# A change to a kernel

A Trainium2 kernel in raw Bass. Each change is traced through the code before it is run; then its result is given, and at the end why.

## The inputs

The reference program's inputs, by name, type and shape:

~~~text
x: float32 [64, 32, 256]
ctx_512: float32 [64, 257, 64]
L0_xattn_Wq: float32 [256, 256]
L0_xattn_Wkv_expand: float32 [512, 64]
L0_xattn_Wout: float32 [256, 256]
L0_attn_g_norm: float32 [256]
L0_attn_Wq: float32 [256, 2048]
L0_attn_Wkv: float32 [256, 256]
L0_attn_Wout: float32 [2048, 256]
L0_attn_g_out: float32 [256]
L0_ffn_Wr: float32 [16, 256]
L0_ffn_br: float32 [16]
L0_ffn_W1: float32 [1024, 256]
L0_ffn_W2: float32 [256, 1024]
L1_xattn_Wq: float32 [2048, 256]
L1_xattn_w_kc_q: float32 [16, 128, 192]
L1_xattn_w_kc_kv: float32 [16, 128, 64]
L1_xattn_W_qr: float32 [16, 192, 64]
L1_xattn_W_kr: float32 [16, 64, 64]
L1_xattn_Wo: float32 [256, 2048]
L1_attn_Wq: float32 [16, 256, 16]
L1_attn_bq: float32 [16, 16]
L1_attn_Wk: float32 [4, 256, 16]
L1_attn_bk: float32 [4, 16]
L1_attn_Wv: float32 [4, 256, 16]
L1_attn_bv: float32 [4, 16]
L1_ffn_router_w: float32 [256, 8]
L1_ffn_gate_w: float32 [8, 256, 512]
L1_ffn_up_w: float32 [8, 256, 512]
L1_ffn_down_w: float32 [8, 512, 256]
~~~

## The kernel

This version passes the check below. Parts that the changes do not touch are left out, as marked.

~~~python
import concourse.bass as bass
from concourse import mybir
from contextlib import ExitStack
F32 = mybir.dt.float32
BF16 = mybir.dt.bfloat16
I32 = mybir.dt.int32
U32 = mybir.dt.uint32
ALU = mybir.AluOpType
ACT = mybir.ActivationFunctionType
X_AXIS = mybir.AxisListType.X
P = 128
BATCH, SEQ, DIM = 64, 32, 256
KEYS, CTX = 257, 64
TOKENS = BATCH * SEQ
TILES = TOKENS // P
TB = P // SEQ
KC = DIM // P
HEADS = 16
HD = DIM // HEADS
GROUPS = 4
PER = HEADS // GROUPS
DH = 128
LN_EPS = 1e-5
MASKED = -1e30
C_IDENT = 0
C_QMASK = 128
C_RMASK = 132
C_CAUSAL = 136
# ... lines 29 to 42 left out
class Link:
    def __init__(self, engine, semaphore, per):
        self.engine, self.semaphore, self.per = engine, semaphore, per
    def tile(self, t):
        self.base, self.made = t * self.per, 0
    def __call__(self, instruction):
        self.made += 1
        assert self.made <= self.per
        instruction.then_inc(self.semaphore, 1)
        self.engine.wait_ge(self.semaphore, self.base + self.made)
    def end(self):
        assert self.made == self.per, (self.made, self.per)
def run_steps(engine, step, first, last, full_from, full_to, unroll=2, tiles=TILES):
# ... lines 56 to 67 left out
class Moments:
# ... lines 69 to 79 left out
    def roots(self, engine, semaphore, eps, scale=1.0):
        link = Link(engine, semaphore, Root.LINKS + 5)
# ... lines 82 to 86 left out
        link(self.nc.vector.tensor_scalar(self.work[:, 0:TILES], self.moments[:, :, 1], scale, eps, ALU.mult, ALU.add))
        self.factors = self.root(link)
        link.end()
    def apply(self, t, x, out):
        return self.nc.vector.tensor_scalar(out, x, row(self.moments, t)[:, 0:1], self.factors[:, bass.ds(t, 1)],
                                            ALU.subtract, ALU.mult)
class RowNorm:
# ... lines 94 to 102 left out
    def __call__(self, link, x, out):
# ... lines 104 to 109 left out
        return nc.vector.tensor_scalar(out, x, self.moments[:, 0:1], rstd, ALU.subtract, ALU.mult)
class Root:
# ... lines 112 to 117 left out
    def __call__(self, link):
        v = self.nc.vector
        link(v.tensor_scalar(self.guess.bitcast(I32), self.v.bitcast(I32), 1, None, ALU.logical_shift_right))
        link(v.tensor_scalar(self.y0.bitcast(I32), self.guess.bitcast(I32), -1.0, float(self.MAGIC), ALU.mult, ALU.add))
        for y, three, out in ((self.y0, 3.0, self.y1), (self.y1, 12.0, self.y2)):
            self.square(link, y)
            link(v.scalar_tensor_tensor(out=out, in0=self.a, scalar=three, in1=y, op0=ALU.subtract, op1=ALU.mult))
        self.square(link, self.y2)
        link(v.tensor_scalar(self.b, self.a, -0.5 / 16 ** 3, 1.5 / 16, ALU.mult, ALU.add))
        link(v.tensor_tensor(self.y3, self.y2, self.b, ALU.mult))
        return self.y3
    def square(self, link, y):
        v = self.nc.vector
        if self.n == 1:
            link(v.scalar_tensor_tensor(out=self.a, in0=y, scalar=self.v, in1=y, op0=ALU.mult, op1=ALU.mult))
        else:
            link(v.tensor_tensor(self.b, y, self.v, ALU.mult))
            link(v.tensor_tensor(self.a, self.b, y, ALU.mult))
def wait_count(engine, semaphore, count):
    if not isinstance(count, int) or count > 0:
        engine.wait_ge(semaphore, count)
def small_attention(nc, name, scope, moments, x_sb, consts, ident, ident16, causal16, loaded, cross, w, ctx32=None, beside=None, background=None):
    sb, pb, sem = scope(name)
    kin = CTX if cross else P
    kchunks = 1 if cross else KC
# ... lines 143 to 151 stand in the diff
    probsT = sb("probsT", [P, HEADS * SEQ])
    top = sb("top", [P, HEADS])
# ... lines 154 to 169 stand in the diff
        @block.tensor
        def _(pe):
            for s, n in loaded:
                pe.wait_ge(s, n)
            def turn(t):
                pe.wait_ge(xn_ready, t + 1)
                for c in range(KC):
                    last = nc.tensor.transpose(ps_T[:, c * P:(c + 1) * P], xn[:, c * P:(c + 1) * P], ident)
                last.then_inc(turned, 1)
            def keys_queries(t):
                pe.wait_ge(xnT_ready, t + 1)
                for m in range(KC):
                    for c in range(kchunks):
                        nc.tensor.matmul(ps_k[:, m * P:(m + 1) * P], w["k"][:, c, m * P:(m + 1) * P],
                                         srcT[:, c, :, 0, :], start=(c == 0), stop=(c == kchunks - 1))
                for m in range(KC):
                    for c in range(KC):
                        last = nc.tensor.matmul(ps_q[:, m * P:(m + 1) * P], w["q"][:, c, m * P:(m + 1) * P],
                                                xnT[:, c, :], start=(c == 0), stop=(c == KC - 1))
                last.then_inc(qk_made, 1)
            def values(t, half):
                wait_count(pe, v_ready, 2 * t + half)
                for n in range(2):
                    b = 2 * half + n
                    for c in range(kchunks):
# ... lines 195 to 221 stand in the diff
                    half = slice(64 * p, 64 * p + 64)
                    for b in range(TB):
                        at = ((p * KC + m) * TB + b) * SEQ
                        last = nc.tensor.matmul(ps_o[half, m * P + b * SEQ:m * P + (b + 1) * SEQ],
                                                v_blocks[u][:, b * GROUPS + g, :, :].rearrange("p h d -> p (h d)"),
                                                probsT[:, at:at + SEQ], start=True, stop=True)
                last.then_inc(o_made, 1)
            def finish(t):
                pe.wait_ge(oT_ready, t + 1)
                for c in range(KC):
                    if cross:
                        last = nc.tensor.matmul(ps_out[:, 0:DIM], oT[:, c, :], w["o"][:, c, :], start=(c == 0), stop=(c == KC - 1))
                    else:
                        last = nc.tensor.transpose(ps_out[:, c * P:(c + 1) * P], oT[:, c, :], ident)
# ... lines 236 to 260 stand in the diff
        if beside:
            block.gpsimd(beside)
        @block.scalar
        def _(act):
# ... lines 265 to 271 stand in the diff
                else:
                    for c in range(KC):
# ... lines 274 to 286 stand in the diff
                if half == 0:
                    wait_count(act, o_made, t - 1)
                for r in range(PER):
                    src = ps_v[:, :].rearrange("p (b n) -> p b n", b=2)[:, :, 0:vw]
                    if cross:
                        src = src.rearrange("p b (g r d) -> p b g r d", g=GROUPS, r=PER)[:, :, :, r, :]
                    else:
                        src = src.rearrange("p b (g d) -> p b g d", g=GROUPS)
# ... lines 295 to 300 stand in the diff
                if cross:
                    nc.scalar.copy(oT[:, :, :], o_view).then_inc(oT_ready, 1)
                else:
                    for m in range(KC):
                        last = nc.scalar.activation(oT[:, m, :], o_view[:, m, :], ACT.Identity, bias=w["bv"][:, m:m + 1])
                    last.then_inc(oT_ready, 1)
            def exponentials(t):
                act.wait_ge(shifted_ready, t + 1)
                nc.scalar.activation(exps[:, :, :], shifted[:, :, :], ACT.Exp).then_inc(exps_ready, 1)
# ... lines 310 to 317 stand in the diff
                    values_out(i + 1, 1 - u, 0)
# ... lines 319 to 334 stand in the diff
                    mask = consts[:, C_QMASK:C_QMASK + PER]
# ... lines 336 to 386 stand in the diff
    out_norm = RowNorm(nc, sb, "out_norm", consts, EPS_LN)
    xn = sb("xn", [P, DIM])
    xnT = [sb(f"xnT{u}", [P, KC, P]) for u in range(2)]
    xn4T = sb("xn4T", [P, KC, TB, 4, SEQ])
    qT = sb("qT", [P, GROUPS, TB, PER, SEQ])
    qT_squared = sb("qT_squared", [P, GROUPS, TB, PER, SEQ])
    k_squared = sb("k_squared", [P, DH])
    k_work = sb("k_work", [P, 8])
    k_sum = sb("k_sum", [P, 1])
    k_root = Root(nc, k_work)
    k_norm = sb("k_norm", [P, DH])
    kT = [sb(f"kT{u}", [P, P]) for u in range(2)]
    v4 = [sb(f"v4{u}", [P, TB, DH]) for u in range(2)]
    q_work = sb("q_work", [P, 8 * HEADS])
    q_root = Root(nc, q_work, HEADS)
    scaled = sb("scaled", [P, HEADS, SEQ])
    exps = sb("exps", [P, HEADS, SEQ])
    probs = sb("probs", [P, HEADS * SEQ])
    probsT = sb("probsT", [P, GROUPS, TB, SEQ])
    total = sb("total", [P, HEADS])
    inverse = sb("inverse", [P, HEADS])
    oT = sb("oT", [P, PER, GROUPS, P])
    out_normed = sb("out_normed", [P, DIM])
    out_scaled = sb("out_scaled", [P, DIM])
    ps_T, ps_k, ps_v = pb("ps_T"), pb("ps_k"), pb("ps_v")
    ps_q = [pb("ps_q0"), pb("ps_q1")]
    ps_scores, ps_o, ps_out = pb("ps_scores"), pb("ps_o"), pb("ps_out")
    ps_norms = ps_T[:, DIM:DIM + HEADS]
    ps_kT = ps_k[:, DH:DH + P]
    names = ("xn_ready turned xnT_ready k_made k_sum_ready k_normed k_turned kT_ready v_made v_ready q_made q_ready "
             "squares_ready scores_made scaled_ready exps_ready probs_ready o_made oT_ready out_made x_ready "
             "dve_roots dve_k dve_q dve_tail dve_out").split()
    s = {n: sem(n) for n in names}
    with nc.Block() as block:
        @block.tensor
        def _(pe):
            for semaphore, n in loaded:
                pe.wait_ge(semaphore, n)
            def queries(t, u, g):
                if g == 0:
                    pe.wait_ge(s["xnT_ready"], t + 1)
                wait_count(pe, s["q_ready"], 4 * t + g - 1)
                for h in range(PER):
                    head = PER * g + h
                    for c in range(KC):
                        last = nc.tensor.matmul(ps_q[g % 2][:, h * P:(h + 1) * P], wq[:, c, head * DH:(head + 1) * DH],
                                                xnT[u][:, c, :], start=(c == 0), stop=(c == KC - 1))
                last.then_inc(s["q_made"], 1)
            def turn(t):
                pe.wait_ge(s["xn_ready"], t + 1)
                wait_count(pe, s["scaled_ready"], t - 1)
                for c in range(KC):
                    last = nc.tensor.transpose(ps_T[:, c * P:(c + 1) * P], xn[:, c * P:(c + 1) * P], ident)
                last.then_inc(s["turned"], 1)
# ... lines 441 to 446 left out
            def turn_keys(t):
                pe.wait_ge(s["k_normed"], t + 1)
                nc.tensor.transpose(ps_kT, k_norm[:, :], ident).then_inc(s["k_turned"], 1)
# ... lines 450 to 456 left out
            def scores(t, u, g, more):
                if g == 0:
                    pe.wait_ge(s["kT_ready"], t + 1)
                    wait_count(pe, s["scaled_ready"], t)
                    if more:
                        pe.wait_ge(s["xnT_ready"], t + 2)
                pe.wait_ge(s["squares_ready"], 4 * t + g + 1)
                for b in range(TB):
                    at = g * TB + b
                    nc.tensor.matmul(ps_scores[:, at * SEQ:(at + 1) * SEQ], qT[:, g, b, :, :].rearrange("p h q -> p (h q)"),
                                     kT[u][:, b * SEQ:(b + 1) * SEQ], start=True, stop=True)
                    last = nc.tensor.matmul(ps_norms[:, at:at + 1], qT_squared[:, g, b, :, :].rearrange("p h q -> p (h q)"),
                                            ones, start=True, stop=True)
                last.then_inc(s["scores_made"], 1)
            def weigh(t, u, r):
                if r == 0:
                    pe.wait_ge(s["v_ready"], t + 1)
                    pe.wait_ge(s["probs_ready"], t + 1)
                wait_count(pe, s["oT_ready"], 4 * t + r)
                rows = slice(SEQ * r, SEQ * (r + 1))
# ... lines 477 to 479 left out
                last.then_inc(s["o_made"], 1)
# ... lines 481 to 510 left out
        def _(act):
            for semaphore, n in loaded:
                act.wait_ge(semaphore, n)
            def queries_out(t, g):
                act.wait_ge(s["q_made"], 4 * t + g + 1)
                nc.scalar.copy(qT[:, g, :, :, :].rearrange("p b h q -> p h b q"),
                               ps_q[g % 2][:, :].rearrange("p (h b q) -> p h b q", h=PER, b=TB)).then_inc(s["q_ready"], 1)
# ... lines 518 to 524 left out
            def key_sums(t):
                act.wait_ge(s["k_made"], t + 1)
                nc.scalar.activation(k_squared[:, :], ps_k[:, 0:DH], ACT.Square, accum_out=k_sum[:, :]).then_inc(s["k_sum_ready"], 1)
            def keys_out(t, u):
                act.wait_ge(s["k_turned"], t + 1)
                nc.scalar.copy(kT[u][:, :], ps_kT).then_inc(s["kT_ready"], 1)
            def outputs_out(t, r):
                act.wait_ge(s["o_made"], 4 * t + r + 1)
                nc.scalar.copy(oT[:, r, :, :], ps_o[:, :].rearrange("p (g t) -> p g t", g=GROUPS)).then_inc(s["oT_ready"], 1)
            def values_out(t, u):
                act.wait_ge(s["v_made"], t + 1)
                nc.scalar.copy(v4[u][:, :, :], ps_v[:, :].rearrange("p (b d) -> p b d", b=TB)).then_inc(s["v_ready"], 1)
            def exponentials(t):
                act.wait_ge(s["scaled_ready"], t + 1)
                nc.scalar.activation(exps[:, :, :], scaled[:, :, :], ACT.Exp).then_inc(s["exps_ready"], 1)
# ... lines 540 to 556 left out
        def _(pool):
            def step(i, u, live):
                for g in range(GROUPS):
                    if live(0):
                        pool.wait_ge(s["q_ready"], 4 * i + g + 1)
                        flat = qT[:, g, :, :, :].rearrange("p b h q -> p (b h q)")
                        nc.gpsimd.tensor_tensor(qT_squared[:, g, :, :, :].rearrange("p b h q -> p (b h q)"), flat, flat,
                                                ALU.mult).then_inc(s["squares_ready"], 1)
            run_steps(pool, step, 0, TILES - 1, 0, TILES - 1, 1)
        @block.vector
        def _(dve):
# ... lines 568 to 575 left out
            def normalise_keys(t):
# ... lines 577 to 581 left out
                nc.vector.tensor_scalar(k_norm[:, :], ps_k[:, 0:DH], rstd, 256.0, ALU.mult, ALU.mult).then_inc(s["k_normed"], 1)
            def softmax_head(t):
                dve.wait_ge(s["scores_made"], 4 * t + 4)
                q_link.tile(t)
                q_link(nc.vector.tensor_scalar(q_work[:, 0:HEADS], ps_norms, 256.0, eps_l2, ALU.mult, ALU.add))
                rstd = q_root(q_link)
                nc.vector.tensor_tensor(scaled[:, :, :], ps_scores[:, :].rearrange("p (h k) -> p h k", h=HEADS),
                                        rstd.unsqueeze(2).to_broadcast([P, HEADS, SEQ]), ALU.mult).then_inc(s["scaled_ready"], 1)
                q_link.end()
            def softmax_tail(t):
                dve.wait_ge(s["exps_ready"], t + 1)
                tail.tile(t)
                tail(nc.vector.reduce_sum(total[:, :], exps[:, :, :], axis=X_AXIS))
                tail(nc.vector.reciprocal(inverse[:, :], total[:, :]))
                tail(nc.vector.tensor_tensor(probs[:, :].rearrange("p (h k) -> p h k", h=HEADS), exps[:, :, :],
                                             inverse[:, :].unsqueeze(2).to_broadcast([P, HEADS, SEQ]), ALU.mult))
                nc.vector.transpose(probsT[:, :, :, :].rearrange("p g b q -> p (g b q)"), probs[:, :]).then_inc(s["probs_ready"], 1)
                tail.end()
# ... lines 600 to 620 left out
def block_routed_ffn(nc, name, scope, moments, x_sb, consts, ident, loaded, wr, br, w1, w2, sel16, background=None):
    sb, pb, sem = scope(name)
    blocks, top_k, chunks = 16, 4, 8
    xn = sb("xn", [P, DIM])
    xnT = sb("xnT", [P, KC, P])
# ... lines 626 to 631 left out
    mask = sb("mask", [P, blocks])
# ... lines 633 to 635 left out
    ps_T, ps_router, ps_out = pb("ps_T"), pb("ps_router"), pb("ps_out")
# ... lines 637 to 640 left out
    s = {n: sem(n) for n in names}
    with nc.Block() as block:
# ... lines 643 to 645 left out
        def _(pe):
            for semaphore, n in loaded:
                pe.wait_ge(semaphore, n)
            def turn(t):
                pe.wait_ge(s["xn_ready"], t + 1)
                for c in range(KC):
                    last = nc.tensor.transpose(ps_T[:, c * P:(c + 1) * P], xn[:, c * P:(c + 1) * P], ident)
                last.then_inc(s["turned"], 1)
# ... lines 654 to 658 left out
            def turn_mask(t):
                pe.wait_ge(s["mask_ready"], t + 1)
                nc.tensor.transpose(ps_router[0:blocks, P:2 * P], mask[:, :], ident).then_inc(s["mask_turned"], 1)
            def up(t):
                for half in range(2):
                    wait_count(pe, s["h_ready"], 2 * t + half - 1)
# ... lines 665 to 697 left out
        def _(act):
            def maskT_out(t):
                act.wait_ge(s["mask_turned"], t + 1)
                nc.scalar.copy(maskT[:, :], ps_router[0:blocks, P:2 * P]).then_inc(s["maskT_ready"], 1)
            def gelu(t, u):
                for half in range(2):
                    act.wait_ge(s["h_made"], 2 * t + half + 1)
# ... lines 705 to 707 left out
            def turned_out(t):
                act.wait_ge(s["turned"], t + 1)
                nc.scalar.copy(xnT[:, :, :], ps_T[:, 0:DIM].rearrange("p (c t) -> p c t", c=KC)).then_inc(s["xnT_ready"], 1)
# ... lines 711 to 719 left out
        def _(dve):
# ... lines 721 to 727 left out
            def choose(t):
# ... lines 729 to 739 left out
                nc.vector.tensor_scalar(mask[:, :], rank[:, :], float(top_k), None, ALU.is_lt).then_inc(s["mask_ready"], 1)
                router.end()
            def apply_mask(t, u):
                dve.wait_ge(s["h_ready"], 2 * t + 2)
                dve.wait_ge(s["spread"], t + 1)
                nc.vector.tensor_tensor(masked[u][:, :, :].rearrange("p f t -> p (f t)"), ps_mask[:, :],
                                        hidden[u][:, :, :].rearrange("p f t -> p (f t)"), ALU.mult).then_inc(s["masked_ready"], 1)
# ... lines 747 to 763 left out
def fold_weights(nc, name, scope, consts, ident, loaded, raw, a_w, b_w, lastT, last_roped, diag):
    sb, pb, sem = scope(name)
    half = HEADS // 2
# ... lines 767 to 776 left out
    s = {n: sem(n) for n in names}
    with nc.Block() as block:
        @block.gpsimd
        def _(pool):
# ... lines 781 to 788 left out
            nc.gpsimd.tensor_tensor(last_cos[:, :], kv[:, :], cos, ALU.mult).then_inc(s["last_products"], 1)
            nc.gpsimd.tensor_tensor(last_sin[:, low], kv[:, high], sin[:, low], ALU.mult).then_inc(s["last_products"], 1)
            nc.gpsimd.tensor_tensor(last_sin[:, high], kv[:, low], sin[:, high], ALU.mult).then_inc(s["last_products"], 1)
# ... lines 792 to 800 left out
        def _(pe):
# ... lines 802 to 840 left out
            nc.tensor.transpose(ps_last[:, 0:BATCH], last_twice[:, :, :].rearrange("b n d -> b (n d)"),
                                ident[0:BATCH, 0:BATCH]).then_inc(s["last_turned"], 1)
# ... lines 843 to 860 left out
        def _(act):
# ... lines 862 to 866 left out
            nc.scalar.copy(lastT[:, :], ps_last[:, 0:BATCH]).then_inc(s["last_out"], 1)
def latent_attention(nc, name, scope, moments, x_sb, consts, ident, ctx_d, last_roped, a_w, b_w, lastT, diag, background=None):
    sb, pb, sem = scope(name)
# ... lines 870 to 872 left out
    xnT = sb("xnT", [P, KC, P])
# ... lines 874 to 878 left out
    kT = [sb(f"kT{u}", [P, TB, KEYS]) for u in range(2)]
    exps = [sb(f"exps{u}", [P, blocks, KEYS]) for u in range(2)]
    top = sb("top", [P, blocks])
    total = [sb(f"total{u}", [P, blocks]) for u in range(2)]
    inverse = [sb(f"inverse{u}", [P, blocks]) for u in range(2)]
# ... lines 884 to 887 left out
    ps_scores = pb("ps_scores", 2048)
    ps_t = [pb("ps_t0"), pb("ps_t1")]
    ps_o, ps_m = pb("ps_o"), pb("ps_m")
# ... lines 891 to 893 left out
    s = {n: sem(n) for n in names}
    with nc.Block() as block:
# ... lines 896 to 934 left out
        def _(pe):
            def turn(t):
                pe.wait_ge(s["xn_ready"], t + 1)
                wait_count(pe, s["k_out"], 2 * t)
                wait_count(pe, s["x_ready"], t - 2)
                for c in range(KC):
                    last = nc.tensor.transpose(ps_m[:, c * P:(c + 1) * P], xn[:, c * P:(c + 1) * P], ident)
                last.then_inc(s["turned"], 1)
# ... lines 943 to 973 left out
            def scores(t, u, b):
                if b == 0:
                    pe.wait_ge(s["q_out"], 2 * t + 2)
                    pe.wait_ge(s["k_out"], 2 * t + 2)
                for k in range(blocks):
                    wait_count(pe, s["exps_ready"], 4 * (TB * t + b) - 3 + k)
                    rows = slice(64 * (k % 2), 64 * (k % 2) + 64)
                    last = nc.tensor.matmul(ps_scores[:, 512 * k:512 * k + KEYS],
                                            qT[u][rows, b, 4 * (k // 2):4 * (k // 2) + 4, :].rearrange("p m q -> p (m q)"),
                                            kT[u][rows, b, :], start=True, stop=True)
                last.then_inc(s["scores_made"], 1)
            def turn_exps(n, v):
                pe.wait_ge(s["exps_ready"], 4 * n + 4)
# ... lines 987 to 989 left out
                nc.tensor.transpose(ps_o[0:blocks, DIM:DIM + P], exps[v][:, :, KEYS - 1], ident).then_inc(s["last_turned"], 1)
# ... lines 991 to 995 left out
            def weigh(n, v, t_par, diag_count, b, is_last):
# ... lines 997 to 1004 left out
                nc.tensor.matmul(ps_o[:, 0:DIM], lastT_exps[v][:, :], diag[t_par][:, b, :], start=True, stop=False,
                                 skip_group_check=True)
# ... lines 1007 to 1059 left out
        def _(act):
            def exponentials(t, b, k):
                if k == 0:
                    act.wait_ge(s["top_ready"], TB * t + b + 1)
                v = b % 2
                nc.scalar.activation(exps[v][:, k, :], ps_scores[:, 512 * k:512 * k + KEYS], ACT.Exp, bias=top[:, k:k + 1],
                                     accum_out=total[v][:, k:k + 1]).then_inc(s["exps_ready"], 1)
            def turned_out(t):
                act.wait_ge(s["turned"], t + 1)
                nc.scalar.copy(xnT[:, :, :], ps_m[:, 0:DIM].rearrange("p (c t) -> p c t", c=KC)).then_inc(s["xnT_ready"], 1)
            def queries_out(t, u, part):
                act.wait_ge(s["q_made"], 2 * t + part + 1)
                nc.scalar.copy(qT[u][:, :, 4 * part:4 * part + 4, :].rearrange("p b m q -> p m b q"),
                               ps_m[:, :].rearrange("p (m b q) -> p m b q", m=4, b=TB)).then_inc(s["q_out"], 1)
            def keys_out(t, u, part):
                if part == 0:
                    nc.scalar.copy(kT[u][:, :, KEYS - 1], lastT[:, bass.ds(t * TB, TB)])
                act.wait_ge(s["k_turned"], 2 * t + part + 1)
                nc.scalar.copy(kT[u][:, 2 * part:2 * part + 2, 0:nkeys], ps_m[:, :].rearrange("p (b n) -> p b n", b=2))\
                  .then_inc(s["k_out"], 1)
# ... lines 1080 to 1083 left out
            def exps_out(n, v):
                act.wait_ge(s["turned1"], n + 1)
                nc.scalar.copy(expsT[v][1][:, :, :], ps_t[1][:, :].rearrange("p (k q) -> p k q", k=blocks)).then_inc(s["out1"], 1)
# ... lines 1087 to 1108 left out
        def _(dve):
# ... lines 1110 to 1113 left out
            def maxima(n):
                dve.wait_ge(s["scores_made"], n + 1)
                view = ps_scores[:, :].rearrange("p (k n) -> p k n", k=blocks)[:, :, 0:KEYS]
                nc.vector.tensor_reduce(top[:, :], view, X_AXIS, ALU.max, negate=True).then_inc(s["top_ready"], 1)
            def exps_out(n, v):
                dve.wait_ge(s["last_turned"], n + 1)
                nc.vector.tensor_copy(lastT_exps[v][:, :], ps_o[0:blocks, DIM:DIM + P]).then_inc(s["last_out"], 1)
                nc.vector.reciprocal(inverse[v][:, :], total[v][:, :]).then_inc(s["dve_inverse"], 1)
# ... lines 1122 to 1150 left out
def route_tokens(nc, name, scope, moments, x_sb, consts, ident, loaded, router_w, xn_all, best_prob, position, slot_expert, sorted_x):
    sb, pb, sem = scope(name)
    flat = TILES * EXPERTS
    xn = sb("xn", [P, DIM])
    xnT = sb("xnT", [P, KC, P])
    ones = sb("ones", [P, P])
    logits, exps, denominator, prob, score, own, counts, sum_a, sum_b, rows = (
        sb(n, [P, TILES, EXPERTS]) for n in "logits exps denominator prob score own counts sum_a sum_b rows".split())
# ... lines 1159 to 1164 left out
    ps_T, ps_logits, ps_before, ps_counts = pb("ps_T"), pb("ps_logits"), pb("ps_before"), pb("ps_counts")
    names = "xn_ready turned xnT_ready xn_kept logits_made logits_out exps_ready chosen counted placed ones_ready dve_roots dve_route scattered".split()
    s = {n: sem(n) for n in names}
    with nc.Block() as block:
# ... lines 1169 to 1189 left out
        def _(act):
            def step(t, u, live):
                act.wait_ge(s["turned"], t + 1)
                nc.scalar.copy(xnT[:, :, :], ps_T[:, 0:DIM].rearrange("p (c t) -> p c t", c=KC)).then_inc(s["xnT_ready"], 1)
                nc.scalar.copy(row(xn_all, t), xn[:, :]).then_inc(s["xn_kept"], 1)
            run_steps(act, step, 0, TILES - 1, 0, TILES - 1, 1)
            act.wait_ge(s["logits_out"], TILES)
            nc.scalar.activation(exps[:, :, :], logits[:, :, :], ACT.Exp, scale=-1.0).then_inc(s["exps_ready"], 1)
        @block.vector
        def _(dve):
# ... lines 1200 to 1215 left out
            dve.wait_ge(s["exps_ready"], 1)
# ... lines 1217 to 1264 left out
def expert_ffn(nc, name, scope, ident, loaded, gate_w, up_w, down_w, slot_expert, sorted_x, sorted_y):
    sb, pb, sem = scope(name)
# ... lines 1267 to 1277 left out
    s = {n: sem(n) for n in names}
    with nc.Block() as block:
# ... lines 1280 to 1294 left out
        def _(pe):
# ... lines 1296 to 1299 left out
            def turn(j, u):
                pe.wait_ge(s[f"x_got{u}"], 8 * j + 16 - 8 * u)
                for c in range(KC):
                    last = nc.tensor.transpose(ps_x[:, c * P:(c + 1) * P], x_in[u][:, c * P:(c + 1) * P], ident)
                last.then_inc(s["x_turned"], 1)
# ... lines 1305 to 1336 left out
        def _(act):
            def step(j, u, live):
# ... lines 1339 to 1342 left out
                if live(1):
                    act.wait_ge(s["x_turned"], j + 2)
                    nc.scalar.copy(xT[1 - u][:, :, :], ps_x[:, 0:DIM].rearrange("p (c t) -> p c t", c=KC)).then_inc(s["xT_ready"], 1)
                if live(-1):
# ... lines 1347 to 1349 left out
                    nc.scalar.copy(y_out[1 - u][:, :], ps_y[:, 0:DIM]).then_inc(s["y_ready"], 1)
            run_steps(act, step, -1, SLOTS, 3, SLOTS - 2, 2, SLOTS)
        @block.vector
        def _(dve):
            def step(j, u, live):
# ... lines 1355 to 1357 left out
                if live(0):
                    dve.wait_ge(s["silu_ready"], j + 1)
                    dve.wait_ge(s["lifted"], j + 1)
                    nc.vector.tensor_tensor(hidden[:, :], silu[:, :], ps_u[u][:, :], ALU.mult).then_inc(s["hidden_ready"], 1)
            run_steps(dve, step, 0, SLOTS, 1, SLOTS - 1, 2, SLOTS)
def combine(nc, name, scope, x_sb, best_prob, position, sorted_y, out):
    sb, pb, sem = scope(name)
    y_in = sb("y_in", [P, TILES, DIM])
    got = [sem(f"got{t}") for t in range(TILES)]
    added, stored = sem("added"), sem("stored")
    out_v = out.rearrange("(t p) n -> p t n", p=P)
    part = 4
    with nc.Block() as block:
# ... lines 1371 to 1376 left out
        def _(dve):
            for t in range(TILES):
                dve.wait_ge(got[t], 16)
                nc.vector.scalar_tensor_tensor(out=x_sb[:, t, :], in0=y_in[:, t, :], scalar=best_prob[:, t:t + 1],
                                               in1=x_sb[:, t, :], op0=ALU.mult, op1=ALU.add).then_inc(added, 1)
# ... lines 1382 to 1387 left out
def program(nc, d, out):
# ... lines 1389 to 1394 left out
    with outer:
        def scope(name, stack=outer):
            def sb(n, shape, dt=F32):
                return stack.enter_context(nc.sbuf_tensor(f"{name}_{n}", shape, dt))
            def pb(n, width=512, dt=F32):
                return stack.enter_context(nc.psum_tensor(f"{name}_{n}", [P, width], dt))
            def sem(n):
                semaphore = nc.alloc_semaphore(f"{name}_{n}")
                if stack is not outer:
                    of_phase.append(semaphore)
                return semaphore
            return sb, pb, sem
        sb, pb, sem = scope("all")
        x_sb = sb("x", [P, TILES, DIM])
        consts = sb("consts", [P, C_ALL])
        ident16 = sb("ident16", [P, P], BF16)
        causal16 = sb("causal16", [P, HEADS * SEQ // 2], BF16)
        ident = consts[:, C_IDENT:C_IDENT + P]
        x_part = 4
        got_consts, got_x = sem("got_consts"), [sem(f"got_x{n}") for n in range(TILES // x_part)]
        made16 = sem("made16")
# ... lines 1416 to 1421 left out
        got_c = sem("got_c")
# ... lines 1423 to 1428 left out
        got_d = sem("got_d")
# ... lines 1430 to 1432 left out
        e_bias = {n: sb(f"e_{n}", [P, KC]) for n in ("bq", "bk", "bv")}
        f_r = sb("f_r", [P, KC, EXPERTS])
        got_e = sem("got_e")
        sorted_x = nc.dram_tensor("sorted_x", (SLOTS * P, DIM), F32, kind="Internal").ap()
        sorted_y = nc.dram_tensor("sorted_y", (SLOTS * P, DIM), F32, kind="Internal").ap()
        zero_filled, zeros_made, got_f = sem("zero_filled"), sem("zeros_made"), sem("got_f")
# ... lines 1439 to 1444 left out
        got_a = sem("got_a")
# ... lines 1446 to 1450 left out
        got_b, b_scaled = sem("got_b"), sem("b_scaled")
        def chunks(ap):
            return ap.rearrange("(c p) n -> p c n", p=P)
        with nc.Block() as block:
# ... lines 1455 to 1473 left out
            def _(dve):
# ... lines 1475 to 1477 left out
                nc.vector.tensor_copy(ident16[:, :], ident).then_inc(made16, 1)
# ... lines 1479 to 1485 left out
        def scale_b(pool):
            pool.wait_ge(got_b, 80)
            for c in range(KC):
                nc.gpsimd.tensor_scalar(b_q[:, c, :], b_q[:, c, :], b_g[:, c:c + 1], None, ALU.mult).then_inc(b_scaled, 1)
                nc.gpsimd.tensor_scalar(b_kv[:, c, :], b_kv[:, c, :], b_g[:, c:c + 1], None, ALU.mult).then_inc(b_scaled, 1)
# ... lines 1491 to 1513 left out
        def load_d(sp):
# ... lines 1515 to 1521 left out
            for dst, src in ((e_q, d["e_wq"]), (e_k, d["e_wk"]), (e_v, d["e_wv"]), (f_r, d["f_wr"])):
                sp.dma_start(dst[:, :, :], chunks(src)).then_inc(got_e, 16)
# ... lines 1524 to 1526 left out
            sp.dma_start(sorted_x.rearrange("(j p) n -> p j n", p=P), zeros[:, :].unsqueeze(1).to_broadcast([P, SLOTS, DIM]))\
              .then_inc(zero_filled, 16)
        phase = ExitStack()
        with phase:
            block_routed_ffn(nc, "ffn0", lambda n: scope(n, phase), moments, x_sb, consts, ident, [(got_c, 64)],
# ... lines 1532 to 1534 left out
        with phase:
            fold_weights(nc, "fold", lambda n: scope(n, phase), consts, ident, [(got_d, 7 * 16)], raw,
# ... lines 1537 to 1543 left out
        def load_experts(sp, dst, src):
            for e in range(EXPERTS):
                sp.dma_start(dst[:, e, :, :], chunks(src[e])).then_inc(got_f, 16)
# ... lines 1547 to 1552 left out
        with phase:
            latent_attention(nc, "xattn1", lambda n: scope(n, phase), moments, x_sb, consts, ident, d["ctx"], last_roped,
# ... lines 1555 to 1558 left out
        with phase:
            small_attention(nc, "attn1", lambda n: scope(n, phase), moments, x_sb, consts, ident, ident16[:, :], causal16[:, :],
# ... lines 1561 to 1563 left out
        with phase:
            own_sb, _, _ = scope("moe_tokens", phase)
            best_prob = own_sb("best_prob", [P, TILES])
            position = own_sb("position", [P, TILES], U32)
            slot_expert = own_sb("slot_expert", [P, SLOTS], I32)
            with ExitStack() as inner:
                xn_all = scope("moe_x", inner)[0]("xn_all", [P, TILES, DIM])
                route_tokens(nc, "route", lambda n: scope(n, inner), moments, x_sb, consts, ident, [(got_e, 7 * 16), (zero_filled, 16)],
                             f_r, xn_all, best_prob, position, slot_expert, sorted_x)
            release_semaphores()
            with ExitStack() as inner:
                expert_ffn(nc, "experts", lambda n: scope(n, inner), ident, [(got_f, 16 * 3 * EXPERTS)],
                           f_gate, f_up, f_down, slot_expert, sorted_x, sorted_y)
            release_semaphores()
            with ExitStack() as inner:
                combine(nc, "combine", lambda n: scope(n, inner), x_sb, best_prob, position, sorted_y, out)
def _tables(np):
    t = np.zeros((P, C_ALL), np.float32)
    p = np.arange(P)
# ... lines 1583 to 1589 stand in the diff
    t[:, C_LOWER:C_LOWER + 256] = (i < i[:, None]).reshape(-1)
    t[:, C_STEPS:C_STEPS + 16] = 128 * i
    t[:, C_RANKS:C_RANKS + 8] = 8 - i[:8]
    t[:, C_SLOT:C_SLOT + 24] = np.arange(24)
    t[:16, C_SEL:C_SEL + 1024] = (np.arange(1024) // 64) == i[:, None]
    freq = (np.float32(1.0) / np.float32(10000.0) ** (np.arange(0, CTX, 2, dtype=np.float32) / np.float32(CTX)))
    angle = np.arange(KEYS, dtype=np.float32)[:, None] * freq[None, :].astype(np.float32)
    cos = np.repeat(np.cos(angle), 2, axis=-1)
    sin = np.repeat(np.sin(angle), 2, axis=-1)
    sin[:, :CTX // 2] *= -1
    t[:, C_COS:C_COS + P] = cos[:2 * P].reshape(P, 2 * CTX)
    t[:, C_SIN:C_SIN + P] = sin[:2 * P].reshape(P, 2 * CTX)
    t[:, C_LASTCOS:C_LASTCOS + CTX] = cos[-1]
    t[:, C_LASTSIN:C_LASTSIN + CTX] = sin[-1]
    t[:, C_ONE] = 1
    return t
def kernel(**inputs):
# ... lines 1607 to 1612 left out
    laid = {
# ... lines 1614 to 1636 left out
        "e_wk": _np.repeat(a["L1_attn_Wk"].transpose(1, 0, 2), PER, axis=1).reshape(DIM, DIM),
        "e_wv": a["L1_attn_Wv"].transpose(1, 0, 2).reshape(DIM, GROUPS * HD),
        "e_bq": a["L1_attn_bq"].reshape(KC, P).T,
        "e_bk": _np.repeat(a["L1_attn_bk"], PER, axis=0).reshape(KC, P).T,
        "e_bv": _np.repeat(a["L1_attn_bv"], PER, axis=0).reshape(KC, P).T,
# ... lines 1642 to 1656 left out
~~~

## The check

Each version is built for the chip and then run in the instruction-level simulator with its race detector on. The run must end, and the outputs must be finite and agree with the reference within bounds. A version can fail by a data race, a semaphore race, a deadlock, NaN or inf, wrong values, a read of memory that it has not written, or a refusal by the build. The simulator fills memory that was never written with NaN and refuses most reads of bytes that still belong to an earlier tile.

## Change 1, to the kernel above

~~~diff
--- before.py
+++ after.py
@@ -143,9 +143,10 @@
     xn = sb("xn", [P, DIM])
     xnT = sb("xnT", [P, KC, P])
     srcT = sb("srcT", [kin, kchunks, TB, 4, SEQ])
-    q_blocks = [sb(f"q_blocks{u}", [P, KC, TB, PER, SEQ]) for u in range(2)]
-    kT = [sb(f"kT{u}", [P, KC, P]) for u in range(2)]
+    q_blocks = sb("q_blocks", [P, KC, TB, PER, SEQ])
+    kT = sb("kT", [P, KC, P])
     v_blocks = [sb(f"v_blocks{u}", [P, TB * GROUPS, PER, HD]) for u in range(2)]
+    scores_sb = sb("scores", [P, HEADS * SEQ])
     shifted = sb("shifted", [P, HEADS, SEQ])
     exps = sb("exps", [P, HEADS, SEQ])
     probs = sb("probs", [P, HEADS * SEQ])
@@ -154,16 +155,16 @@
     total = sb("total", [P, HEADS])
     inverse = sb("inverse", [P, HEADS])
     oT = sb("oT", [P, KC, P])
-    ps_Tk = pb("ps_Tk")
-    ps_T, ps_k = ps_Tk[:, 0:DIM], ps_Tk[:, DIM:2 * DIM]
+    ps_T, ps_k = pb("ps_T"), pb("ps_k")
     ps_q, ps_v = pb("ps_q"), pb("ps_v")
-    ps_scores = [pb(f"ps_scores{u}", 1024) for u in range(2)]
-    ps_o = pb("ps_o")
+    ps_scores = [pb("ps_scores0"), pb("ps_scores1")]
+    ps_pT, ps_o = pb("ps_pT"), pb("ps_o")
     ps_out = ps_o
     vw = DIM if cross else GROUPS * HD
     xn_ready, turned, xnT_ready = sem("xn_ready"), sem("turned"), sem("xnT_ready")
     qk_made, v_made, q_ready, k_ready, v_ready = (sem(n) for n in ("qk_made", "v_made", "q_ready", "k_ready", "v_ready"))
-    scores_made, shifted_ready, exps_ready = sem("scores_made"), sem("shifted_ready"), sem("exps_ready")
+    scores_made, scores_out, shifted_ready, exps_ready = (sem(n) for n in ("scores_made", "scores_out", "shifted_ready", "exps_ready"))
+    probs_turned, probsT_ready = sem("probs_turned"), sem("probsT_ready")
     probs_ready, o_made, oT_ready, out_made, x_ready = (sem(n) for n in ("probs_ready", "o_made", "oT_ready", "out_made", "x_ready"))
     dve_roots, dve_s1, dve_s2 = (sem(n) for n in ("dve_roots", "dve_s1", "dve_s2"))
     with nc.Block() as block:
@@ -195,27 +196,28 @@
                         last = nc.tensor.matmul(ps_v[:, n * DIM:n * DIM + vw], srcT[:, c, b, :, :].rearrange("p r k -> p (r k)"),
                                                 w["v"][:, c, :], start=(c == 0), stop=(c == kchunks - 1))
                 last.then_inc(v_made, 1)
-            def scores(t, u, g):
-                if g == 0:
-                    pe.wait_ge(q_ready, t + 1)
-                    pe.wait_ge(k_ready, t + 1)
-                    wait_count(pe, shifted_ready, t - 1)
-                    for p in range(2):
-                        nc.tensor.matmul(ps_scores[u][:, 512 * p:512 * p + 256], ident16, causal16, start=True, stop=False,
-                                         skip_group_check=True)
-                m, p = g // 2, g % 2
-                half = slice(64 * p, 64 * p + 64)
-                for b in range(TB):
-                    at = 512 * p + (m * TB + b) * SEQ
-                    last = nc.tensor.matmul(ps_scores[u][:, at:at + SEQ],
-                                            q_blocks[u][half, m, b, :, :].rearrange("p h q -> p (h q)"),
-                                            kT[u][half, m, b * SEQ:(b + 1) * SEQ], start=False, stop=True,
-                                            skip_group_check=True)
-                if g == GROUPS - 1:
-                    last.then_inc(scores_made, 1)
+            def scores(t):
+                pe.wait_ge(q_ready, t + 1)
+                pe.wait_ge(k_ready, t + 1)
+                wait_count(pe, scores_out, t)
+                for p in range(2):
+                    nc.tensor.matmul(ps_scores[p][:, 0:256], ident16, causal16, start=True, stop=False, skip_group_check=True)
+                    half = slice(64 * p, 64 * p + 64)
+                    for m in range(KC):
+                        for b in range(TB):
+                            rows = slice(b * SEQ, (b + 1) * SEQ)
+                            last = nc.tensor.matmul(ps_scores[p][rows, m * P:(m + 1) * P], kT[half, m, rows],
+                                                    q_blocks[half, m, b, :, :].rearrange("p h q -> p (h q)"),
+                                                    start=False, stop=True, skip_group_check=True)
+                last.then_inc(scores_made, 1)
+            def turn_probs(t):
+                pe.wait_ge(probs_ready, t + 1)
+                for g in range(GROUPS):
+                    last = nc.tensor.transpose(ps_pT[:, g * P:(g + 1) * P], probs[:, g * P:(g + 1) * P], ident)
+                last.then_inc(probs_turned, 1)
             def weigh(t, u):
                 pe.wait_ge(v_ready, 2 * t + 2)
-                pe.wait_ge(probs_ready, t + 1)
+                pe.wait_ge(probsT_ready, t + 1)
                 wait_count(pe, x_ready, t)
                 for g in range(GROUPS):
                     m, p = g // 2, g % 2
@@ -236,25 +238,21 @@
                 last.then_inc(out_made, 1)
             def step(i, u, live):
                 if live(0):
-                    scores(i, u, 0)
+                    scores(i)
+                if live(-1):
+                    turn_probs(i - 1)
                 if live(1):
                     keys_queries(i + 1)
-                if live(0):
-                    scores(i, u, 1)
                 if live(-1):
                     weigh(i - 1, 1 - u)
                 if live(1):
                     values(i + 1, 0)
-                if live(0):
-                    scores(i, u, 2)
                 if live(-1):
                     finish(i - 1)
-                if live(0):
-                    scores(i, u, 3)
+                if live(2):
+                    turn(i + 2)
                 if live(1):
                     values(i + 1, 1)
-                if live(2):
-                    turn(i + 2)
             run_steps(pe, step, -2, TILES, 2, TILES - 3)
         if background:
             block.sync(background)
@@ -265,7 +263,7 @@
             def turned_out(t):
                 act.wait_ge(turned, t + 1)
                 wait_count(act, v_made, 2 * t)
-                last = nc.scalar.copy(xnT[:, :, :], ps_T.rearrange("p (c t) -> p c t", c=KC))
+                last = nc.scalar.copy(xnT[:, :, :], ps_T[:, 0:DIM].rearrange("p (c t) -> p c t", c=KC))
                 if cross:
                     last = nc.scalar.copy(srcT[:, 0, :, :, :], ctx32[:, bass.ds(t, 1), :].rearrange("p a (b k) -> p (a b) k", b=TB)
                                           .unsqueeze(2).to_broadcast([CTX, TB, 4, SEQ]))
@@ -274,13 +272,13 @@
                         last = nc.scalar.copy(srcT[:, c, :, :, :], ps_T[:, c * P:(c + 1) * P].rearrange("p (b k) -> p b k", b=TB)
                                               .unsqueeze(2).to_broadcast([P, TB, 4, SEQ]))
                 last.then_inc(xnT_ready, 1)
-            def keys_out(t, u):
+            def keys_out(t):
                 act.wait_ge(qk_made, t + 1)
                 if cross:
-                    last = nc.scalar.copy(kT[u][:, :, :], ps_k.rearrange("p (c t) -> p c t", c=KC))
+                    last = nc.scalar.copy(kT[:, :, :], ps_k[:, 0:DIM].rearrange("p (c t) -> p c t", c=KC))
                 else:
                     for m in range(KC):
-                        last = nc.scalar.activation(kT[u][:, m, :], ps_k[:, m * P:(m + 1) * P], ACT.Identity, bias=w["bk"][:, m:m + 1])
+                        last = nc.scalar.activation(kT[:, m, :], ps_k[:, m * P:(m + 1) * P], ACT.Identity, bias=w["bk"][:, m:m + 1])
                 last.then_inc(k_ready, 1)
             def values_out(t, u, half):
                 act.wait_ge(v_made, 2 * t + half + 1)
@@ -295,6 +293,9 @@
                     dst = v_blocks[u][:, half * 8:(half + 1) * 8, r, :].rearrange("p (b g) d -> p b g d", b=2)
                     last = nc.scalar.activation(dst, src, ACT.Copy, scale=consts[:, C_RMASK + r:C_RMASK + r + 1])
                 last.then_inc(v_ready, 1)
+            def probsT_out(t):
+                act.wait_ge(probs_turned, t + 1)
+                nc.scalar.copy(probsT[:, :], ps_pT[:, :]).then_inc(probsT_ready, 1)
             def outputs_out(t):
                 act.wait_ge(o_made, t + 1)
                 o_view = ps_o[:, 0:DIM].rearrange("p (c t) -> p c t", c=KC)
@@ -310,8 +311,12 @@
             for s, n in loaded:
                 act.wait_ge(s, n)
             def step(i, u, live):
+                if live(-1):
+                    probsT_out(i - 1)
                 if live(1):
-                    keys_out(i + 1, 1 - u)
+                    keys_out(i + 1)
+                if live(0):
+                    exponentials(i)
                 if live(-1):
                     outputs_out(i - 1)
                 if live(1):
@@ -319,16 +324,14 @@
                     values_out(i + 1, 1 - u, 1)
                 if live(2):
                     turned_out(i + 2)
-                if live(0):
-                    exponentials(i)
             run_steps(act, step, -2, TILES, 2, TILES - 3)
         @block.vector
         def _(dve):
-            s1, s2 = Link(dve, dve_s1, 1), Link(dve, dve_s2, 3)
+            s1, s2 = Link(dve, dve_s1, 1), Link(dve, dve_s2, 2)
             for s, n in loaded:
                 dve.wait_ge(s, n)
             moments.roots(dve, dve_roots, EPS_LN)
-            def queries_out(t, u):
+            def queries_out(t):
                 dve.wait_ge(qk_made, t + 1)
                 for m in range(KC):
                     src = ps_q[:, m * P:(m + 1) * P].rearrange("p (b q) -> p b q", b=TB)
@@ -336,51 +339,54 @@
                     src = src.unsqueeze(2).to_broadcast([P, TB, PER, SEQ])
                     mask = mask.unsqueeze(1).unsqueeze(3).to_broadcast([P, TB, PER, SEQ])
                     if cross:
-                        last = nc.vector.tensor_tensor(q_blocks[u][:, m, :, :, :], src, mask, ALU.mult)
+                        last = nc.vector.tensor_tensor(q_blocks[:, m, :, :, :], src, mask, ALU.mult)
                     else:
                         last = None
                         for b in range(TB):
                             last = nc.vector.scalar_tensor_tensor(
-                                out=q_blocks[u][:, m, b, :, :], in0=src[:, b, :, :], scalar=w["bq"][:, m:m + 1],
+                                out=q_blocks[:, m, b, :, :], in0=src[:, b, :, :], scalar=w["bq"][:, m:m + 1],
                                 in1=mask[:, b, :, :], op0=ALU.add, op1=ALU.mult)
                 last.then_inc(q_ready, 1)
             def softmax_tail(t):
                 dve.wait_ge(exps_ready, t + 1)
-                wait_count(dve, o_made, t)
                 s2.tile(t)
                 s2(nc.vector.reduce_sum(total[:, :], exps[:, :, :], axis=X_AXIS))
                 s2(nc.vector.reciprocal(inverse[:, :], total[:, :]))
-                s2(nc.vector.tensor_tensor(probs[:, :].rearrange("p (h k) -> p h k", h=HEADS), exps[:, :, :],
-                                           inverse[:, :].unsqueeze(2).to_broadcast([P, HEADS, SEQ]), ALU.mult))
-                nc.vector.transpose(probsT[:, :], probs[:, :]).then_inc(probs_ready, 1)
                 s2.end()
+                wait_count(dve, probs_turned, t)
+                nc.vector.tensor_tensor(probs[:, :].rearrange("p (h k) -> p h k", h=HEADS), exps[:, :, :],
+                                        inverse[:, :].unsqueeze(2).to_broadcast([P, HEADS, SEQ]), ALU.mult).then_inc(probs_ready, 1)
             def residual(t):
                 dve.wait_ge(out_made, t + 1)
                 nc.vector.tensor_tensor(row(x_sb, t), row(x_sb, t), ps_out[:, 0:DIM], ALU.add).then_inc(x_ready, 1)
                 dve.wait_ge(x_ready, t + 1)
                 moments.take(t, row(x_sb, t))
-            def softmax_head(t, u):
+            def softmax_head(t):
                 dve.wait_ge(scores_made, t + 1)
+                for p in range(2):
+                    last = nc.vector.transpose(scores_sb[:, p * 256:(p + 1) * 256], ps_scores[p][:, 0:256])
+                last.then_inc(scores_out, 1)
+                dve.wait_ge(scores_out, t + 1)
                 s1.tile(t)
-                view = ps_scores[u][:, :].rearrange("p (a h k) -> p a h k", a=2, k=SEQ)[:, :, 0:HEADS // 2, :]
-                s1(nc.vector.reduce_max(top[:, :].rearrange("p (a h) -> p a h", a=2), view, axis=X_AXIS))
-                nc.vector.tensor_tensor(shifted[:, :, :].rearrange("p (a h) k -> p a h k", a=2), view,
-                                        top[:, :].rearrange("p (a h) -> p a h", a=2).unsqueeze(3).to_broadcast([P, 2, HEADS // 2, SEQ]),
+                view = scores_sb[:, :].rearrange("p (h k) -> p h k", h=HEADS)
+                s1(nc.vector.reduce_max(top[:, :], view, axis=X_AXIS))
+                nc.vector.tensor_tensor(shifted[:, :, :], view, top[:, :].unsqueeze(2).to_broadcast([P, HEADS, SEQ]),
                                         ALU.subtract).then_inc(shifted_ready, 1)
                 s1.end()
             def normalise(t):
                 wait_count(dve, turned, t)
                 moments.apply(t, row(x_sb, t), xn[:, :]).then_inc(xn_ready, 1)
             def step(i, u, live):
+                if live(0):
+                    softmax_head(i)
+                if live(1):
+                    queries_out(i + 1)
                 if live(2):
                     normalise(i + 2)
-                if live(1):
-                    queries_out(i + 1, 1 - u)
+                if live(0):
+                    softmax_tail(i)
                 if live(-1):
                     residual(i - 1)
-                if live(0):
-                    softmax_head(i, u)
-                    softmax_tail(i)
             run_steps(dve, step, -2, TILES, 2, TILES - 3)
 def shared_key_attention(nc, name, scope, moments, x_sb, consts, ident, loaded, wq, wkv, wo, g_out):
     sb, pb, sem = scope(name)
@@ -1583,7 +1589,7 @@
     t[:, C_IDENT:C_IDENT + P] = np.eye(P)
     t[:, C_QMASK:C_QMASK + PER] = ((p // HD % PER)[:, None] == np.arange(PER)) * HD ** -0.5
     t[:, C_RMASK:C_RMASK + 4] = (p // SEQ)[:, None] == np.arange(4)
-    t[:, C_CAUSAL:C_CAUSAL + SEQ] = np.where(np.arange(SEQ) > (p % SEQ)[:, None], MASKED, 0.0)
+    t[:, C_CAUSAL:C_CAUSAL + SEQ] = np.where(np.arange(SEQ) < (p % SEQ)[:, None], MASKED, 0.0)
     t[:, C_BEFORE:C_BEFORE + P] = p[:, None] < p
     t[:, C_LN:C_LN + 3] = LN_EPS, LN_EPS ** 2, 1e-12
     i = np.arange(16)
~~~

### Trace

1. Hunks in order.
- Allocation: `q_blocks` and `kT` lose their second copy. `scores_sb` [128, 512] is new. `ps_T` and `ps_k` get separate tensors, each `ps_scores` shrinks from 1024 to 512 columns, and `ps_pT` is new. Semaphores `scores_out`, `probs_turned` and `probsT_ready` are new.
- PE: `scores` now writes keys on partitions and (h q) on columns. `turn_probs` is new, `weigh` waits on `probsT_ready`, and the step is reordered.
- ACT: `ps_T` and `ps_k` are sliced, `kT` loses its index, `probsT_out` is new, and `exponentials` moves earlier.
- DVE: `s2` holds 2 links. The transpose of probs leaves, and transposes of the scores arrive in `softmax_head`. `softmax_tail` waits on `probs_turned`, and the step is reordered.
- Table: the causal comparison flips from `>` to `<`.

2. Space. Banks: T, k, q, v, scores0, scores1, pT and o, each 512 fp32 = 2 KiB, make 8 of 8. The old set was Tk, q, v, 2x2 scores and o, also 8. SBUF: `q_blocks` gives back 1024*4 = 4 KiB, `kT` 1 KiB, and `scores_sb` takes 2 KiB. That is a net shrink.

3. Are the new score matmuls legal and the shapes right? `kT[half, m, rows]` is [64, 32] starting at partition 0 or 64. The moving operand is [64, 128] on the same half. The output is `ps_scores[p][rows, m*P:(m+1)*P]`, 32 partitions at 0/32/64/96 and 128 columns. The tile position is (64p, 32b), which the Trainium skill's tensor-engine page allows: row from the operand start, column from the output start. The row half p only writes bank p, so two 64-row tiles never meet in one bank. Different b are column tiles in different quadrants, which may run together.

4. Does accumulation hold? The identity matmul with `start=True` covers 128 partitions x 256 columns and sets every bit there. Then each (b, m) matmul with `start=False` adds once to its quadrant and 128 columns: 4 x 2 blocks of 32 x 128 fill 128 x 256 exactly. No second `start=True` touches that bank in the tile. The full-height identity matmul shares array rows with the half tiles, and matmuls complete in program order, so the mask is in place first.

5. Is the mask oriented right? Column index inside a 32-block is q, partition % 32 is k. `np.arange(SEQ) < (p % SEQ)` masks q < k, which is causal in this layout. The lines that spread it into `causal16` are left out; no other printed code reads `C_CAUSAL` or `causal16` with the old orientation.

6. Do the layouts compose? Bank p holds [(b k), (m h q)]. The DVE transpose turns each 32x32 block in place, giving `scores_sb` [(b q), p*256 + m*128 + h*32 + k]. Viewed as 16 heads of 32 keys, head = 8p + 4m + h; max, sum and scaling run over k for one query. `probs` keeps this layout. `turn_probs` with g = 2p + m sends columns g*128.. to `ps_pT[(h k), g*128 + b*32 + q]`. `weigh` reads `at = ((p * KC + m) * TB + b) * SEQ`, that is g*128 + 32b: (h k) rows, q columns. That matches `v_blocks`, whose partitions are masked by C_RMASK in 32-row groups. The 32x32 block transpose suffices for the scores since each block holds the keys and queries of one b and one head; the full-size transposes, of `probs`, are done on PE. DVE may read fp32 PSUM and takes a single input here.

7. Is single `kT`/`q_blocks` overwritten early? `keys_out(i+1)` and `queries_out(i+1)` wait `qk_made >= i+2`. That increment sits on the last matmul of `keys_queries(i+1)`, issued after `scores(i)` in the PE step. Matmuls finish in order, so `scores(i)` has read both. For i = 0: qk_made 2 follows scores(0). The reverse hazard, `keys_queries(i+1)` over `ps_k`/`ps_q`, closes on `pe.wait_ge(q_ready, t + 1)` and the k_ready wait in `scores(i)`.

8. `ps_scores` reuse: `wait_count(pe, scores_out, t)`; one increment per tile on the second DVE transpose, which completes after the first in the strict FIFO. `scores_sb`: `dve.wait_ge(scores_out, t + 1)` before the max. Overwriting it in tile t+1 comes after `softmax_tail(t)` waited `exps_ready >= t+1`, which followed `shifted_ready`. The same chain covers `top` and `shifted`.

9. `exps`: could `exponentials(i)` overwrite it while the multiply of i-1 reads? ACT runs `probsT_out(i-1)` first, waiting probs_turned i, which follows probs_ready i, which the multiply raises. Ordered. `inverse` closes on the same chain, since reciprocal(i) waits on exps_ready i+1. `probs`: `wait_count(dve, probs_turned, t)` before the rewrite. `total` is covered by links; two calls, two slots in `s2`.

10. `ps_pT`: `turn_probs(i-1)` follows `weigh(i-2)`, which waited probsT_ready i-1, so the copy of i-2 is out. `probsT`: its rewrite for i-1 waits probs_turned i, behind `weigh(i-2)` on PE. `probs_turned` and `probsT_ready` each have one producer.

11. `turn` now precedes `values(i+1, 1)`. Does `srcT` get overwritten? `turned_out(i+2)` waits `v_made >= 2i+4`, both halves of i+1. `ps_T` is free since `keys_queries(i+1)` waited xnT_ready i+2. `v_blocks[1-u]` still closes on o_made >= i, `weigh(i-1)`. `ps_o` closes on `wait_count(pe, x_ready, t)`.

12. Deadlock, middle step i. PE: scores(i) needs step i-1 results. turn_probs(i-1) needs softmax_tail(i-1), which needs exponentials(i-1), which ACT reaches after keys_out(i), whose qk_made i+1 came in PE step i-1. keys_queries(i+1) needs turned_out(i+1), end of ACT step i-1: turned i+2 and v_made 2i+2, both in PE step i-1. weigh(i-1) needs probsT_out(i-1), first in ACT step i, right after turn_probs. finish needs outputs_out(i-1), behind exponentials(i), whose shifted_ready is first in DVE step i. turn(i+2) needs normalise(i+2), ahead of softmax_tail(i). values(i+1,1) needs values_out(i+1,0). DVE residual(i-1) needs finish(i-1), which needs nothing later on DVE. No cycle.

13. Ends: i = -2 runs only normalise(0), turn(0), turned_out(0). i = -1 makes keys, queries and values of 0 and turn(1). i = 0 waits scores_out 0, skipped. i = TILES runs turn_probs, probsT_out, weigh, finish, outputs_out and residual of tile 63/4 = 15; all producers ran. `run_steps` bounds are unchanged.

14. Weighing. No fault followed from any step. The riskiest new access is the rewrite of the single `kT`/`q_blocks`, closed by `qk_made` behind `scores(i)`; next the PSUM-sourced DVE transpose and 64x32 tiles, which the rules allow. The forecast is that the version passes, with residual doubt on a builder rule for these operands.

Verdict before the run: it passes the check (chance of passing: 85 in 100).

### Result

The version passed the check.

## Why change 1 passed

A near version failed with a data race:

~~~text
PsumBankConflict: PSUM bank conflict (core 0): PE WRITE(xattn0_ps_Tk) and the earlier Activation READ(xattn0_ps_Tk) both use PSUM bank 0, partitions 0-31, and nothing orders them: the earlier instruction is Activation instruction #3 and engine PE is only synchronized with Activation instructions through #2.
Prior Instruction I-546 : ACT TensorCopy wait:S[xattn0_qk_made]>=1 out=[dt.float32@xattn0_kT_set:[[256, 128], [1, 256]]] in=[dt.float32@xattn0_ps_Tk_set+256:[[512, 128], [1, 256]]]  update:S[xattn0_k_ready]++1
[cut]
~~~

From that version to this one:

~~~diff
--- before.py
+++ after.py
@@ -156,6 +156,5 @@
     inverse = sb("inverse", [P, HEADS])
     oT = sb("oT", [P, KC, P])
-    ps_Tk = pb("ps_Tk")
-    ps_T, ps_k = ps_Tk[:, 0:DIM], ps_Tk[:, DIM:2 * DIM]
+    ps_T, ps_k = pb("ps_T"), pb("ps_k")
     ps_q, ps_v = pb("ps_q"), pb("ps_v")
     ps_scores = [pb("ps_scores0"), pb("ps_scores1")]
@@ -265,5 +264,5 @@
                 act.wait_ge(turned, t + 1)
                 wait_count(act, v_made, 2 * t)
-                last = nc.scalar.copy(xnT[:, :, :], ps_T.rearrange("p (c t) -> p c t", c=KC))
+                last = nc.scalar.copy(xnT[:, :, :], ps_T[:, 0:DIM].rearrange("p (c t) -> p c t", c=KC))
                 if cross:
                     last = nc.scalar.copy(srcT[:, 0, :, :, :], ctx32[:, bass.ds(t, 1), :].rearrange("p a (b k) -> p (a b) k", b=TB)
@@ -277,5 +276,5 @@
                 act.wait_ge(qk_made, t + 1)
                 if cross:
-                    last = nc.scalar.copy(kT[:, :, :], ps_k.rearrange("p (c t) -> p c t", c=KC))
+                    last = nc.scalar.copy(kT[:, :, :], ps_k[:, 0:DIM].rearrange("p (c t) -> p c t", c=KC))
                 else:
                     for m in range(KC):
~~~

The weak place is `turn(i + 2)`, which the change moves ahead of `values(i + 1, 1)`. In the old kernel `ps_Tk` held both `ps_T` and `ps_k`. There `values(i + 1, 1)` came first and waited, through `wait_count(pe, v_ready, 2 * t + half)`, for `values_out(i + 1, 0)`. ACT issues that copy after `keys_out(i + 1)`, so the read of `ps_k` was over.

The near version keeps the shared bank. In step -1, PE runs `keys_queries(0)`, `values(0, 0)` and then `turn(1)`, with no wait for `keys_out(0)`. The message fits: ACT #1 and #2 are likely the two copies of `turned_out(0)`, whose `xnT_ready` PE saw. #3 is the printed copy waiting `qk_made` >= 1. The PE writer is cut, but in the printed order only `turn(1)` writes `ps_Tk` between `keys_queries(0)` and PE's next wait on ACT, in `values(0, 1)`. Disjoint columns do not help: the PSUM page of the Trainium skill forbids two engines in one bank and quadrant at once, and the message names bank 0, partitions 0-31.

`ps_T, ps_k = pb("ps_T"), pb("ps_k")` gives each tensor 512 fp32 columns, a whole 2 KiB bank. `turn` then needs only the earlier copies out of `ps_T`, which `pe.wait_ge(xnT_ready, t + 1)` in `keys_queries` orders. Shrinking the scores to one bank each leaves room: eight banks in all.

On a chip. No chip run of this version is shown, and a pass in the simulator leaves that open.

The trace in hindsight. The forecast was right. Steps 2 and 11 decide it together: separate tensors in eight banks, and "`ps_T` is free since `keys_queries(i+1)` waited xnT_ready i+2". Step 11 saw that `turn` now precedes `values(i+1, 1)`, but did not name the `v_ready` wait on which the shared bank had relied, nor say that the split makes it needless for `turn` (it still guards `ps_v`); step 14 ranked `kT` and `q_blocks` as riskiest instead.

Step 13 is false in "tile 63/4 = 15": TILES is 64 * 32 / 128 = 16, so the last tile is 16 - 1 = 15, while 63/4 is 15.75. Its loop bounds rest on the body of `run_steps`, and step 5 on the spread of `causal16`, both left out. The pass settles, in the simulator, the doubt over the PSUM-sourced transpose and the score tiles.

To carry over. When a PE write is moved ahead of another PE instruction, list the waits of the instruction it passed and check whether one of them kept another engine's read of the same PSUM bank and quadrant apart from it, also in the first steps.
